# A change to a kernel

A Trainium2 kernel in raw Bass for eight cores. Each change is traced through the code before it is run; then its result is given, and at the end why.

## The inputs

From the reference program:

~~~python
kernel_name = 'mk_adaln_d1_jaxref_1024_45a2c3'
~~~

The reference program's inputs, by name, type and shape, before any split over the cores:

~~~text
L0_attn_X: float32 [8, 2048, 1024]
L0_attn_Wq: float32 [1024, 1024]
L0_attn_Wk: float32 [1024, 1024]
L0_attn_Wv: float32 [1024, 1024]
L0_attn_W_G: float32 [1024, 1024]
L0_attn_W_O: float32 [1024, 1024]
L0_ffn_W1: float32 [1024, 4096]
L0_ffn_b1: float32 [4096]
L0_ffn_quantum_phases: float32 [4096]
L0_ffn_quantum_weights_real: float32 [4096]
L0_ffn_quantum_weights_imag: float32 [4096]
L0_ffn_W2: float32 [4096, 1024]
L0_ffn_b2: float32 [1024]
L0_c: float32 [8, 1024]
L0_wmod: float32 [1024, 6144]
~~~

## The kernel

This version passes the check below. Parts that the changes do not touch are left out, as marked.

~~~python
import numpy as np
import ml_dtypes
from contextlib import ExitStack
import concourse.bass as bass
import concourse.mybir as mybir
from concourse.bass_utils import run_bass_kernel_spmd
F32 = mybir.dt.float32
BF16 = mybir.dt.bfloat16
AF = mybir.ActivationFunctionType
ALU = mybir.AluOpType
AX = mybir.AxisListType
S, D, H, DH = 2048, 1024, 8, 128
DFF = 4096
NT = 4
NHEAD = NT * H
MAGIC = 12582912.0
PI_HI = float(np.float32(3.140625))
PI_LO = float(np.float32(np.pi - 3.140625))
GAMMAS = 1.0 - np.exp2(-5.0 - np.arange(8, dtype=np.float64))
GAMMA_C = [float(g ** 128) for g in GAMMAS]
def host_constants():
    cst = {}
    cst["id_bf"] = np.eye(128, dtype=np.float32).astype(ml_dtypes.bfloat16)
    n = np.arange(128, dtype=np.float64)
    keep = (n[None, :] >= n[:, None])
    cst["keep"] = keep.astype(np.float32)
    cst["cols"] = np.concatenate(
        [np.stack([GAMMAS[h] ** (-n) for h in range(8)], axis=1),
         np.full((128, 1), 1e-5),
         np.stack([1e-6 * 128.0 * GAMMAS[h] ** (-2.0 * n) for h in range(8)], axis=1)],
        axis=1).astype(np.float32)
    return cst
STREAM = [("ca", dk) for dk in range(8)] + [("sa", dk) for dk in range(8)]
N_EARLY = len(STREAM)
STREAM += [("x", 4 + i) for i in range(12)]
N_X = len(STREAM)
STREAM += [("x2", i) for i in range(16)]
ITEM = {key: i for i, key in enumerate(STREAM)}
MODSEG = {"sa": 0, "ca": 1, "ga": 2, "sb": 3, "cb": 4, "gb": 5}
COLUMN = {key: i for i, key in enumerate([(nm, k) for nm in ("ga", "sb", "cb", "gb") for k in range(8)])}
def stream_table():
    slot, nth, behind = [], [], {}
    count, last = [0] * 8, [None] * 8
    for i in range(len(STREAM)):
        s = i % 8 if i < N_EARLY else (i - N_EARLY) % 4 if i < N_X + 8 else (i - N_X) % 2
        slot.append(s)
        nth.append(count[s])
        if last[s] is not None:
            behind[i] = last[s]
        count[s] += 1
        last[s] = i
    return slot, nth, behind
# ... lines 53 to 63 left out
    for key, slot in place.items():
# ... lines 65 to 67 left out
def xres_table():
    place = [n % 5 if n < 32 else (n - 32) % 3 for n in range(64)]
    return place, [place[:n].count(place[n]) for n in range(64)]
GT_BY_PE = [n for n in range(32) if n // 8 in (0, 3)]
GT_BY_DMA = [n for n in range(32) if n not in GT_BY_PE]
WO_ORDER = (4, 5, 0, 1, 2, 3, 6, 7)
def vg_kind(t, j):
    first, second = ("g", "v") if t == 0 else ("v", "g")
    return (first if j < 8 else second), (j % 8) // 4, j % 4
HT_STEP = [[], [], [], [], [0], [1, 2], [3, 4], [5, 6, 7]]
MOD_STEP = [[], [], [0], [1], [2, 3], [4], [5, 6], [7]]
def bank_table():
    order = [("hT", 0, dk) for dk in range(8)] + [("vg", 0, j) for j in range(16)]
    first = len(order)
# ... lines 82 to 92 left out
    for fk in range(32):
# ... lines 94 to 106 left out
    for i, key in enumerate(order):
# ... lines 108 to 111 left out
def build_program():
    nc = bass.Bass("TRN2", target_bir_lowering=False)
    X_h = nc.dram_tensor("L0_attn_X", [S, D], F32, kind="ExternalInput").ap()
    Wq_h = nc.dram_tensor("Wq_by_head", [D, D], F32, kind="ExternalInput").ap()
    Wk_h = nc.dram_tensor("Wk_by_head", [D, D], F32, kind="ExternalInput").ap()
    Wv_h = nc.dram_tensor("L0_attn_Wv", [D, D], F32, kind="ExternalInput").ap()
    Wg_h = nc.dram_tensor("L0_attn_W_G", [D, D], F32, kind="ExternalInput").ap()
    Wo_h = nc.dram_tensor("L0_attn_W_O", [D, D], F32, kind="ExternalInput").ap()
    W1_h = nc.dram_tensor("L0_ffn_W1", [D, DFF], F32, kind="ExternalInput").ap()
    W2_h = nc.dram_tensor("L0_ffn_W2", [DFF, D], F32, kind="ExternalInput").ap()
    vec_h = nc.dram_tensor("vecs", [128, 128], F32, kind="ExternalInput").ap()
    b2_h = nc.dram_tensor("L0_ffn_b2", [1, D], F32, kind="ExternalInput").ap()
    c_h = nc.dram_tensor("c_row", [1, D], F32, kind="ExternalInput").ap()
    wmT_h = nc.dram_tensor("wmod_T", [6 * D, D], F32, kind="ExternalInput").ap()
    cst_h = {}
    for name, arr in host_constants().items():
        dt = BF16 if arr.dtype == ml_dtypes.bfloat16 else F32
        cst_h[name] = nc.dram_tensor(name, list(arr.shape), dt, kind="ExternalInput").ap()
    x2_h = nc.dram_tensor("x2_scratch", [S, D], F32).ap()
    out_h = nc.dram_tensor("OUT", [S, D], F32, kind="ExternalOutput").ap()
    BASE = 16512
    def at(name, off, shape, dtype=F32):
        return nc.alloc_sbuf_tensor_at(name, shape, dtype, offset=BASE + off)
# ... lines 135 to 145 left out
    w2 = [at("w2q0", 81920, [128, 8, 1024], BF16), at("w2q1", 114688, [128, 8, 1024], BF16),
          at("w2q2", 98304, [128, 8, 1024], BF16), at("w2q3", 65536, [128, 8, 1024], BF16)]
    act = at("act", 131072, [128, 32, 512], BF16)
    A = 131072
# ... lines 150 to 176 left out
    xres = [at(f"xres{i}", 188416 + 2048 * i if i < 3 else 192512 + 2048 * i, [128, 512]) for i in range(5)]
    quant = at("quant", 188416, [128, 6, 96])
    gb = at("gb", 194560, [128, 1024])
# ... lines 180 to 183 left out
    C = 208896
# ... lines 185 to 214 left out
    def hT_of(tt):
        return hbuf[tt % 2] if tt < 4 else hT0
    slot_of, nth_of, behind = stream_table()
    row_of = row_slot_table()
    xr_of, xr_nth = xres_table()
    banks, order = bank_table()
    with ExitStack() as ctx:
        def sem(name):
            return ctx.enter_context(nc.semaphore(name))
        psum = [ctx.enter_context(nc.psum_tensor(f"pb{i}", [128, 512], F32)) for i in range(8)]
# ... lines 225 to 255 left out
        s_v = sem("s_dve_chain")
# ... lines 257 to 269 left out
        s_sc = sem("s_scores_mm")
        s_ktp = sem("s_kT_mm")
        s_mask = sem("s_scores_masked")
        s_ktm = sem("s_kT_copied")
        s_kv = sem("s_kv_mm")
        s_m3 = sem("s_m123_ready")
        s_m4 = sem("s_m4_ready")
        s_mb = sem("s_mb_cast")
        s_mp = sem("s_mp_cast")
        s_av = sem("s_av_mm")
        s_gsq = sem("s_gn_squares")
        s_gstd = sem("s_gn_std")
        s_gated = sem("s_gated_ready")
        s_xl = [sem(f"s_xres{i}_loaded") for i in range(5)]
        s_st = [sem(f"s_xres{i}_stored") for i in range(5)]
        s_nmr = sem("s_ln_offset_ready")
        s_l2v = sem("s_ln2_var_ready")
        s_l2s = sem("s_ln2_std_ready")
        s_sin = sem("s_sin_ready")
        s_act = sem("s_act_ready")
        s_outr = sem("s_out_ready")
        s_tr = [sem(f"s_hpre{c}_transposed") for c in range(4)]
        s_gtp = sem("s_gated_transposed_mm")
        s_gtc = sem("s_gated_transposed_copied")
        s_gtr = [sem(f"s_gated{i}_transposed") for i in range(3)]
        s_h2 = sem("s_h_modulated_in_place")
        def wait_full(eng, key):
            b, u = banks[key]
            eng.wait_ge(s_full[b], u + 1)
        def wait_copied(eng, key):
            b, u = banks[key]
            eng.wait_ge(s_free[b], u + 1)
        def bank(key):
            return psum[banks[key][0]]
        def sem_full(key):
            return s_full[banks[key][0]]
        def sem_copied(key):
            return s_free[banks[key][0]]
        with nc.Block("blk") as blk:
            @blk.sync
            def _(sync):
                def stored(n):
                    sync.wait_ge(s_st[xr_of[n]], 16 * (xr_nth[n] + 1))
                def issue(key):
                    kind, k = key
                    i = ITEM[key]
                    dst = slots[slot_of[i]]
                    if kind in MODSEG:
                        src = wmT_h[MODSEG[kind] * 1024 + k * 128:MODSEG[kind] * 1024 + (k + 1) * 128, :]
                    elif kind == "x":
                        src = X_h[k * 128:(k + 1) * 128, :]
                    else:
                        for e in (2 * k, 2 * k + 1):
                            stored(e)
                        src = x2_h[k * 128:(k + 1) * 128, :]
                    if i in behind:
                        sync.wait_ge(s_cons, behind[i] + 1)
                    sync.dma_start(dst[:, :], src).then_inc(s_ld[slot_of[i]], 16)
                def res_load(n):
                    e = n % 32
                    rows, cs = slice((e // 2) * 128, (e // 2 + 1) * 128), slice((e % 2) * 512, (e % 2 + 1) * 512)
                    if n >= 32:
                        stored(e)
                        src = x2_h[rows, cs]
                    else:
                        src = X_h[rows, cs]
                    sync.dma_start(xres[xr_of[n]][:, :], src).then_inc(s_xl[xr_of[n]], 16)
                def res_store(n):
                    e = n % 32
                    rows, cs = slice((e // 2) * 128, (e // 2 + 1) * 128), slice((e % 2) * 512, (e % 2 + 1) * 512)
                    if n < 32:
                        wait_copied(sync, ("wo", e // 8, e % 8))
                        dst = x2_h[rows, cs]
                    else:
                        sync.wait_ge(s_outr, e + 1)
                        dst = out_h[rows, cs]
                    sync.dma_start(dst, xres[xr_of[n]][:, :]).then_inc(s_st[xr_of[n]], 16)
                    if 5 <= n + 3 < 32:
                        stored(n - 2)
                        res_load(n + 3)
                    elif n == 31:
                        for m in (30, 31, 27):
                            stored(m)
                        sync.wait_ge(s_l2v, 16)
                        for m in range(32, 35):
                            res_load(m)
                    elif 35 <= n + 2 < 64:
                        stored(n - 1)
                        res_load(n + 2)
                def transposed(tt):
                    for c in range(4):
                        last = ("x", 4 * tt + c) if tt < 4 else ("x2", 4 * (tt - 4) + c)
                        sync.wait_ge(s_cons, ITEM[last] + 1)
                        sync.dma_start_transpose(hT_of(tt)[:, :, c * 128:(c + 1) * 128], hpre[:, c, :]
                                                 ).then_inc(s_tr[c], 16)
                def gated_transposed(n):
                    if n not in GT_BY_DMA:
                        return
                    sync.wait_ge(s_gated, n + 1)
                    if n % 8 == 0 and n >= 16:
                        wait_full(sync, ("wo", n // 8 - 2, 7))
                    sync.dma_start_transpose(
                        gT[(n // 8) % 2][:, n % 8, :].rearrange("p (c d) -> p c d", c=4),
                        gated[n % 3][:, :, :].rearrange("p c d -> p (c d)")).then_inc(s_gtr[n % 3], 16)
                def first_x(c):
                    sync.dma_start(x0[c][:, :], X_h[c * 128:(c + 1) * 128, :]).then_inc(s_x0[c], 16)
                for c in range(4):
                    first_x(c)
                for dk in range(8):
                    issue(("ca", dk))
                for dk in range(8):
                    if dk < 4:
                        sync.wait_ge(s_wg[4 + dk], 16)
                    issue(("sa", dk))
                for k in range(8):
                    if k == 4:
                        sync.wait_ge(s_x0n, 4)
                    sync.dma_start(wvf[k][:, :], Wv_h[k * 128:(k + 1) * 128, :]).then_inc(s_wvf[k], 16)
                for c in range(4):
                    sync.wait_ge(s_wqk[c // 2], 32)
                    issue(("x", 4 + c))
                sync.wait_ge(s_qdone, 1)
                for n in range(3):
                    res_load(n)
# ... lines 394 to 397 left out
                for n in range(2, 8):
                    gated_transposed(n)
                wait_full(sync, ("k", 7))
                sync.wait_ge(s_wod, 8)
                for n in (3, 4):
                    res_load(n)
# ... lines 404 to 410 left out
                for n in (14, 15):
                    gated_transposed(n)
                wait_full(sync, ("k", 15))
                transposed(3)
                for g in range(8):
                    if g >= 2:
                        gated_transposed(14 + g)
                    res_store(8 + g)
                    if g % 2 == 0:
                        issue(("x2", g // 2))
                for n in (22, 23):
                    gated_transposed(n)
                wait_full(sync, ("k", 23))
                transposed(4)
                for g in range(8):
                    if g >= 2:
                        gated_transposed(22 + g)
                    res_store(16 + g)
                    if g % 2 == 0:
                        issue(("x2", 4 + g // 2))
                for n in (30, 31):
                    gated_transposed(n)
                for g in range(8):
                    res_store(24 + g)
                for t in range(NT):
                    if 1 <= t < 3:
                        for c in range(4):
                            issue(("x2", 4 * t + 4 + c))
                    for m in range(8):
                        if t < 3 and m == 0:
                            wait_full(sync, ("w1", t, 31))
                            transposed(5 + t)
                        res_store(32 + 8 * t + m)
                for n in range(61, 64):
                    stored(n)
            @blk.gpsimd
            def _(gpsimd):
                def head_weights(h):
                    for dst, src in ((wq, Wq_h), (wk, Wk_h)):
                        gpsimd.dma_start(dst[:, h, :, :], src[h * 128:(h + 1) * 128, :]
                                         ).then_inc(s_wqk[h], 16)
                def centre_right(k):
                    gpsimd.wait_ge(s_vm, k + 1)
                    gpsimd.tensor_tensor(wv[:, k, 512:1024].rearrange("p (h d) -> p h d", h=4),
                                         wvf[k][:, 512:1024].rearrange("p (h d) -> p h d", h=4),
                                         vmean[:, k, 4:8].unsqueeze(2).to_broadcast([128, 4, 128]),
                                         ALU.add).then_inc(s_wvp, 1)
                def row_load(nm, k):
                    slot, _ = row_of[(nm, k)]
                    if nm in MODSEG:
                        src = wmT_h[MODSEG[nm] * 1024 + k * 128:MODSEG[nm] * 1024 + (k + 1) * 128, :]
                    else:
                        src = Wo_h[k * 128:(k + 1) * 128, :]
                    gpsimd.dma_start(rows[slot][:, :], src).then_inc(s_lr[slot], 16)
                def summed(nm, k):
                    gpsimd.wait_ge(s_col, COLUMN[(nm, k)] + 1)
                def w1_block(q, dk):
                    gpsimd.dma_start(w1[q][:, dk, :],
                                     W1_h[dk * 128:(dk + 1) * 128, q * 1024:(q + 1) * 1024]
                                     ).then_inc(s_w1[q], 16)
                def w2_block(q, f):
                    fk = 8 * q + f
                    gpsimd.dma_start(w2[q][:, f, :], W2_h[fk * 128:(fk + 1) * 128, :]).then_inc(s_w2[q], 16)
                gpsimd.memset(ones[:, :], 1.0).then_inc(s_ones, 1)
                gpsimd.wait_ge(s_x0[2], 16)
# ... lines 476 to 509 left out
                def hpre_free(tt):
                    for c in range(4):
                        gpsimd.wait_ge(s_tr[c], 16 * (tt - 1))
# ... lines 513 to 516 left out
                    summed("sb", k - 4)
                    row_load("sb", k)
                for k in range(8):
                    if k == 2:
                        hpre_free(3)
                    summed("sb" if k < 4 else "cb", k + 4 if k < 4 else k - 4)
                    row_load("cb", k)
                wait_full(gpsimd, ("wo", 1, 7))
                for k in range(2):
                    row_load("gb", k)
                for k in range(2, 4):
                    summed("cb", k + 2)
                    row_load("gb", k)
                for k in range(4, 8):
                    summed("gb", k - 4)
                    row_load("gb", k)
                for dk in range(8):
                    wait_full(gpsimd, ("vg", 3, 7 + dk))
                    w1_block(0, dk)
                for h in range(8):
                    wait_full(gpsimd, ("q", 24 + h))
                    w1_block(1, h)
                    w1_block(2, h)
                for h in range(8):
                    wait_full(gpsimd, ("w1", 0, h) if h > 0 else ("k", 31))
                    w1_block(3, h)
                gpsimd.wait_ge(s_gated, 32)
                for f in range(8):
                    wait_full(gpsimd, ("w1", 0, f + 8))
                    w2_block(0, f)
                for n in (28, 29):
                    gpsimd.wait_ge(s_st[xr_of[n]], 16 * (xr_nth[n] + 1))
                wait_copied(gpsimd, ("wo", 3, 6))
                gpsimd.dma_start(gbb2[:, :], b2_h.to_broadcast([128, D])).then_inc(s_b2, 16)
                gpsimd.wait_ge(s_cons, ITEM[("x2", 7)] + 1)
                for f in range(8):
                    wait_full(gpsimd, ("w1", 0, f + 16))
                    w2_block(1, f)
                wait_full(gpsimd, ("wo", 3, 7))
                for f in range(8):
                    wait_full(gpsimd, ("w1", 0, f + 24))
                    w2_block(2, f)
                for f in range(8):
                    w2_block(3, f)
            @blk.tensor
            def _(tensor):
                pos = [0]
                def take(key):
                    assert order[pos[0]] == key, (order[pos[0]], key)
                    pos[0] += 1
                    b, u = banks[key]
                    if u > 0:
                        tensor.wait_ge(s_free[b], u)
                    return psum[b]
                def transposes_h(tt, dk):
                    p = take(("hT", tt, dk))
                    if dk == 0:
                        tensor.wait_ge(s_cons, ITEM[("x", 4 * tt + 3)] + 1)
                    for c in range(4):
                        mm = tensor.matmul(p[:, c * 128:(c + 1) * 128], hpre[:, c, dk * 128:(dk + 1) * 128],
                                           id_bf[:, :], start=True, stop=True)
                    mm.then_inc(sem_full(("hT", tt, dk)), 1)
                def first_transposes():
                    p = [take(("hT", 0, dk)) for dk in range(8)]
                    for c in range(4):
                        tensor.wait_ge(s_x0n, c + 1)
                        for dk in range(8):
                            mm = tensor.matmul(p[dk][:, c * 128:(c + 1) * 128],
                                               hpre[:, c, dk * 128:(dk + 1) * 128],
                                               id_bf[:, :], start=True, stop=True)
                            if c == 3:
                                mm.then_inc(sem_full(("hT", 0, dk)), 1)
                def first_g():
                    p = [take(("vg", 0, j)) for j in range(8)]
# ... lines 591 to 604 left out
                    for j in range(8):
                        half = vg_kind(0, j)[1]
                        for dk in (6, 7):
                            mm = tensor.matmul(p[j][:, :], sa_b[:, dk, :], wg[:, dk, half * 512:(half + 1) * 512],
                                               start=False, stop=(dk == 7))
                        mm.then_inc(sem_full(("vg", 0, j)), 1)
                def first_v():
                    p = {}
                    for dk in range(8):
# ... lines 614 to 619 left out
                        for j in range(8, 16):
# ... lines 621 to 626 left out
                            if dk == 7:
                                mm.then_inc(sem_full(("vg", 0, j)), 1)
                def gate_rows(i):
                    t = 1 if i == 0 else 4
                    tensor.wait_ge(s_diag, i + 1)
                    tensor.wait_ge(s_mask, 8 * t)
                    tensor.wait_ge(s_ktm, 8 * t)
                    for half in range(2):
                        tensor.matmul(psum[3 + half][:, :], ones[:, :], diag[i][:, 4 * half:4 * half + 4, :],
                                      start=True, stop=True).then_inc(s_rowf, 1)
                def vg(t, j):
                    w, half, c = vg_kind(t, j)
                    p = take(("vg", t, j))
                    wt = wv if w == "v" else wg
                    for dk in range(8):
# ... lines 642 to 646 left out
                        mm = tensor.matmul(p[:, :], hT_of(t)[:, dk, c * 128:(c + 1) * 128],
                                           wt[:, dk, half * 512:(half + 1) * 512],
                                           start=(dk == 0), stop=(dk == 7))
                    mm.then_inc(sem_full(("vg", t, j)), 1)
                def proj(name, wt, n):
                    t, h = n // 8, n % 8
                    p = take((name, n))
                    if t == 0:
                        tensor.wait_ge(s_wqk[h], 32)
                    for dk in range(8):
                        mm = tensor.matmul(p[:, :], wt[:, h, dk, :], hT_of(t)[:, dk, :],
                                           start=(dk == 0), stop=(dk == 7))
                    mm.then_inc(sem_full((name, n)), 1)
                def skt(n):
                    q, k = qring[n % 3], kring[n % 2]
# ... lines 662 to 681 left out
                def gt(n):
                    tensor.wait_ge(s_gated, n + 1)
                    if moved[0] > 0:
                        tensor.wait_ge(s_gtc, moved[0])
                    moved[0] += 1
                    last = min(n + 2, 8 * (n // 8) + (6 if n % 8 == 4 else 7))
                    if n < 24:
                        tensor.wait_ge(s_m4, last + 1)
                    else:
                        tensor.wait_ge(s_m3, last + 1)
                    for c in range(4):
                        mm = tensor.matmul(psum[5][:, c * 128:(c + 1) * 128], gated[n % 3][:, c, :], id_bf[:, :],
                                           start=True, stop=True)
                    mm.then_inc(s_gtp, 1)
# ... lines 696 to 712 left out
                def av(n):
                    t, h = n // 8, n % 8
                    p = psum[6 + n % 2]
                    tensor.wait_ge(s_mask, n + 1)
                    tensor.wait_ge(s_mb, n + 1)
                    if t > 0:
                        tensor.wait_ge(s_mp, n - 7)
                    if n >= 2:
                        tensor.wait_ge(s_gated, n - 1)
                    for c in range(4):
                        out = p[:, c * 128:(c + 1) * 128]
                        cross = t > 0 or c > 0
                        mm = tensor.matmul(out, abuf[n % 2][:, c, :], v_sb[:, c, h * 128:(h + 1) * 128],
                                           start=True, stop=not cross)
                        if cross:
                            st = mp[:, h, :] if c == 0 else mb[:, c - 1, :]
                            mm = tensor.matmul(out, qring[n % 3][:, c, :], st, start=False, stop=True)
                    mm.then_inc(s_av, 1)
                def out_proj(t, g):
                    c, half = g // 2, g % 2
                    p = take(("wo", t, g))
                    if g == 0:
# ... lines 735 to 742 left out
                    for h in range(8):
                        mm = tensor.matmul(p[:, :], gT[t % 2][:, h, c * 128:(c + 1) * 128],
                                           wo[:, h, half * 512:(half + 1) * 512],
                                           start=(h == 0), stop=(h == 7))
                    mm.then_inc(sem_full(("wo", t, g)), 1)
                def tail(t, j):
                    n0 = 8 * t
                    if j == 0:
                        skt(n0 + 7)
                        if t == 3:
                            av(n0 + 6)
                        if n0 in GT_BY_PE:
                            gt(n0 + 4)
                    elif j == 1:
                        if t < 3:
                            av(n0 + 6)
                        kv(n0 + 7)
                    elif j == 3:
                        av(n0 + 7)
                    if j in (3, 5, 7) and n0 in GT_BY_PE:
                        gt(n0 + 4 + j // 2)
                def w2_part(p, m, fks, first, last):
                    c, half = m // 2, m % 2
                    for fk in fks:
                        mm = tensor.matmul(p[:, :], act[:, fk, c * 128:(c + 1) * 128],
                                           w2[fk // 8][:, fk % 8, half * 512:(half + 1) * 512],
                                           start=(first and fk == fks[0]), stop=(last and fk == fks[-1]))
                    return mm
                tensor.wait_ge(s_crow, 16)
                tensor.wait_ge(s_ones, 1)
                for half in range(2):
                    tensor.matmul(psum[6 + half][:, :], ones[0:1, :], c_row[:, half * 512:(half + 1) * 512],
                                  start=True, stop=True).then_inc(s_crm, 1)
                tensor.wait_ge(s_id, 16)
                tensor.wait_ge(s_silu, 2)
                first_transposes()
                first_g()
                first_v()
                for t in range(NT):
                    for j in range(16 if t > 0 else 0):
                        tail(t - 1, j)
                        if t == 1 and j == 11:
                            gate_rows(0)
                        vg(t, j)
                    for s in range(8):
                        n = 8 * t + s
                        proj("q", wq, n)
# ... lines 790 to 804 left out
                for t in range(NT):
                    for fk in range(32):
# ... lines 807 to 814 left out
                        for dk in range(8):
                            if fk == 0:
                                tensor.wait_ge(s_h2, 8 * (t + 2) + dk + 1)
                            mm = tensor.matmul(p[:, :], w1[q][:, dk, f * 128:(f + 1) * 128], hT0[:, dk, :],
                                               start=(dk == 0), stop=(dk == 7))
                        mm.then_inc(sem_full(("w1", t, fk)), 1)
                        if t == 0 and 10 <= fk < 18:
                            out_proj(3, fk - 10)
# ... lines 823 to 827 left out
                                tensor.wait_ge(s_gated, 32)
                                tensor.wait_ge(s_rowc, 4)
                    if t == 0:
                        down = []
                        for q in (0, 1):
                            tensor.wait_ge(s_w2[q], 128)
                            tensor.wait_ge(s_act, 8 * q + 8)
                            for m in range(8):
                                if q == 0:
                                    down.append(take(("w2", 0, m)))
                                w2_part(down[m], m, range(8 * q, 8 * q + 8), q == 0, False)
                        for m in range(8):
                            for q in (2, 3):
                                if m == 0:
                                    tensor.wait_ge(s_w2[q], 128)
                                    tensor.wait_ge(s_act, 8 * q + 8)
                                mm = w2_part(down[m], m, range(8 * q, 8 * q + 8), False, q == 3)
                            mm.then_inc(sem_full(("w2", 0, m)), 1)
                    else:
                        for m in range(8):
                            p = take(("w2", t, m))
                            for q in range(4):
                                if m == 0:
                                    tensor.wait_ge(s_act, 32 * t + 8 * q + 8)
                                mm = w2_part(p, m, range(8 * q, 8 * q + 8), q == 0, q == 3)
                            mm.then_inc(sem_full(("w2", t, m)), 1)
                assert pos[0] == len(order) and moved[0] == len(GT_BY_PE)
            @blk.scalar
            def _(scalar):
                def hT_copy(tt, dk):
                    key = ("hT", tt, dk)
                    wait_full(scalar, key)
                    scalar.activation(hT_of(tt)[:, dk, :], bank(key)[:, :], AF.Identity,
                                      bias=sa_c[:, dk:dk + 1], scale=ca_c[:, dk:dk + 1]
                                      ).then_inc(sem_copied(key), 1)
                def modulate(tt, dk):
                    sc, bi = (ca_c, sa_c) if tt < 4 else (cb_c, sb_c)
                    if dk == 0:
                        for c in range(4):
                            scalar.wait_ge(s_tr[c], 16 * (tt - 1))
                        if tt == 4:
                            scalar.wait_ge(s_bcol, 1)
                    scalar.activation(hT_of(tt)[:, dk, :], hT_of(tt)[:, dk, :], AF.Identity,
                                      bias=bi[:, dk:dk + 1], scale=sc[:, dk:dk + 1]).then_inc(s_h2, 1)
                def first_scale(dk):
                    scalar.wait_ge(s_ca1, dk + 1)
                    wait_copied(scalar, ("hT", 0, dk))
                    scalar.activation(hT1[:, dk, :], hT0[:, dk, :], AF.Copy, scale=ca_c[:, dk:dk + 1]
                                      ).then_inc(s_hc, 1)
                def first_modulate(dk):
                    scalar.wait_ge(s_cons, ITEM[("sa", dk)] + 1)
                    scalar.wait_ge(s_hc, dk + 1)
                    scalar.activation(hT0[:, dk, :], hT0[:, dk, :], AF.Identity,
                                      bias=sa_c[:, dk:dk + 1], scale=ca_c[:, dk:dk + 1]).then_inc(s_h0, 1)
                def centre_left(k):
                    scalar.wait_ge(s_vm, k + 1)
                    for h in range(4):
                        op = scalar.activation(wv[:, k, h * 128:(h + 1) * 128], wvf[k][:, h * 128:(h + 1) * 128],
                                               AF.Identity, bias=vmean[:, k, h:h + 1])
                    op.then_inc(s_wva, 1)
                def gate_copy(i, dst):
                    for half in range(2):
                        scalar.wait_ge(s_rowf, 2 * i + half + 1)
                        scalar.activation(dst[:, half * 512:(half + 1) * 512], psum[3 + half][:, :], AF.Copy
                                          ).then_inc(s_rowc, 1)
                def vg_copy(t, j):
                    w, half, c = vg_kind(t, j)
                    key = ("vg", t, j)
                    if t > 0 and j == 8:
                        scalar.wait_ge(s_gated, 8 * t)
                    wait_full(scalar, key)
                    dst = v_sb if w == "v" else g_sb
                    scalar.activation(dst[:, c, half * 512:(half + 1) * 512], bank(key)[:, :],
                                      AF.Copy if w == "v" else AF.Silu).then_inc(sem_copied(key), 1)
                def k_copy(n):
                    key = ("k", n)
                    wait_full(scalar, key)
                    scalar.activation(kring[n % 2][:, :, :], bank(key)[:, :], AF.Copy
                                      ).then_inc(sem_copied(key), 1)
                def gt_copy(n):
                    scalar.wait_ge(s_gtp, GT_BY_PE.index(n) + 1)
                    scalar.activation(gT[(n // 8) % 2][:, n % 8, :], psum[5][:, :], AF.Copy).then_inc(s_gtc, 1)
                def q_copy(n):
                    key = ("q", n)
                    wait_full(scalar, key)
                    scalar.activation(qring[n % 3][:, :, :], bank(key)[:, :], AF.Copy
                                      ).then_inc(sem_copied(key), 1)
                def ktm_copy(n):
                    scalar.wait_ge(s_ktp, n + 1)
                    scalar.activation(ktm[n % 2][:, :, :], psum[4][:, :], AF.Copy,
                                      scale=cols[:, n % 8:n % 8 + 1]).then_inc(s_ktm, 1)
                def squares(n):
                    p = psum[6 + n % 2]
                    scalar.wait_ge(s_av, n + 1)
                    for c in range(4):
                        op = scalar.activation(junk[:, c, :], p[:, c * 128:(c + 1) * 128], AF.Square,
                                               accum_out=ss[:, n % 2, c:c + 1])
                    op.then_inc(s_gsq, 1)
                    scalar.wait_ge(s_gsq, n + 1)
                    scalar.activation(gstd[:, n % 2, :], ss[:, n % 2, :], AF.Sqrt,
                                      bias=cols[:, 9 + n % 8:10 + n % 8], scale=1.0 / 128.0
                                      ).then_inc(s_gstd, 1)
                def m4_cast(n):
                    h = n % 8
                    scalar.wait_ge(s_m4, n + 1)
                    scalar.activation(mp[:, h, :], mst[:, h, :], AF.Copy, scale=GAMMA_C[h]
                                      ).then_inc(s_mp, 1)
                def m_cast(n):
                    scalar.wait_ge(s_m3, n + 1)
                    scalar.activation(mb[:, :, :], chain[n % 2][:, :, :], AF.Copy,
                                      scale=GAMMA_C[n % 8]).then_inc(s_mb, 1)
                def ln_std(b):
                    scalar.wait_ge(s_lnv, b)
                    scalar.activation(stdA[:, :], mvA[:, :, 1], AF.Sqrt, bias=cols[:, 8:9]
                                      ).then_inc(s_lns, 1)
                def ln2_std(t):
                    scalar.wait_ge(s_l2v, 4 * (t + 1))
                    scalar.activation(std2[:, 4 * t:4 * t + 4], mv2[:, 4 * t:4 * t + 4, 1], AF.Sqrt,
                                      bias=cols[:, 8:9]).then_inc(s_l2s, 1)
# ... lines 947 to 966 left out
                def tail_behind(t, j):
                    if j == 1 and t < 3:
                        m_cast(8 * t + 7)
                    if j in (3, 5, 7) and 8 * t in GT_BY_PE:
                        gt_copy(8 * t + 4 + j // 2)
# ... lines 972 to 976 left out
                for half in range(2):
                    scalar.wait_ge(s_crm, half + 1)
                    scalar.activation(silu_r[:, half * 512:(half + 1) * 512], psum[6 + half][:, :], AF.Silu
                                      ).then_inc(s_silu, 1)
# ... lines 981 to 1066 left out
            def _(vector):
                chained = [0]
                def after(inst):
                    chained[0] += 1
                    inst.then_inc(s_v, 1)
                    vector.wait_ge(s_v, chained[0])
                def loaded(key):
                    i = ITEM[key]
                    vector.wait_ge(s_ld[slot_of[i]], 16 * (nth_of[i] + 1))
                    return slots[slot_of[i]]
                def quantum_args():
                    x, k, r = [quant[:, i, :] for i in (0, 1, 2)]
                    th, b1 = vecs[:, 32:64], vecs[:, 0:32]
                    vector.tensor_copy(x[:, 0:32], th)
                    vector.tensor_scalar(x[:, 32:64], th, float(np.pi / 2), None, ALU.add)
                    after(vector.scalar_tensor_tensor(x[:, 64:96], b1, 0.1, th, ALU.mult, ALU.add))
                    after(vector.tensor_scalar(k, x, float(1.0 / np.pi), MAGIC, ALU.mult, ALU.add))
                    after(vector.tensor_scalar(k, k, MAGIC, None, ALU.subtract))
                    after(vector.scalar_tensor_tensor(r, k, -PI_HI, x, ALU.mult, ALU.add))
                    after(vector.scalar_tensor_tensor(r, k, -PI_LO, r, ALU.mult, ALU.add))
                    vector.sem_inc(s_qarg, 1)
                def quantum_signs():
                    k, r, p, sg = [quant[:, i, :] for i in (1, 2, 3, 5)]
                    after(vector.tensor_scalar(p, k, 0.5, MAGIC, ALU.mult, ALU.add))
                    after(vector.tensor_scalar(p, p, MAGIC, None, ALU.subtract))
                    after(vector.scalar_tensor_tensor(p, p, -2.0, k, ALU.mult, ALU.add))
                    after(vector.scalar_tensor_tensor(p, p, -2.0, p, ALU.mult, ALU.mult))
                    after(vector.tensor_scalar(sg, p, 1.0, None, ALU.add))
                    vector.tensor_copy(be_c[:, :], r[:, 64:96])
                def quantum_amplitude():
                    sc, sg = quant[:, 4, :], quant[:, 5, :]
                    wr, wi = vecs[:, 64:96], vecs[:, 96:128]
                    vector.wait_ge(s_qsin, 1)
                    after(vector.tensor_mul(sc[:, 0:64], sc[:, 0:64], sg[:, 0:64]))
                    vector.tensor_mul(sc[:, 0:32], sc[:, 0:32], wi)
                    after(vector.tensor_mul(sc[:, 32:64], sc[:, 32:64], wr))
                    after(vector.tensor_add(sc[:, 0:32], sc[:, 0:32], sc[:, 32:64]))
                    after(vector.scalar_tensor_tensor(sc[:, 0:32], sc[:, 0:32], 0.1, wi, ALU.mult, ALU.mult))
                    after(vector.tensor_mul(ap_c[:, :], sc[:, 0:32], sg[:, 64:96]))
                    vector.sem_inc(s_qdone, 1)
                def ln_stats(srcs, part=range(4)):
                    for c in part:
                        x = srcs(c)
                        vector.bn_stats(st6[:, c, 0, :], x[:, 0:512])
                        op = vector.bn_stats(st6[:, c, 1, :], x[:, 512:1024])
                    if 3 not in part:
                        return
                    after(op)
                    for c in range(4):
                        op = vector.bn_aggr(mvA[:, c, :], st6[:, c, :, :])
                    op.then_inc(s_lnv, 1)
                def ln_normalise(b, srcs, used, part=range(4)):
                    if 0 in part:
                        vector.wait_ge(s_lns, b)
                        after(vector.reciprocal(rstdA[:, :], stdA[:, :]))
                        if b <= 2:
                            wait_full(vector, ("hT", b - 1, 7))
                    for c in part:
                        if b == 3:
                            vector.wait_ge(s_tr[c], 16)
                        vector.tensor_scalar(hpre[:, c, :], srcs(c)[:, :], mvA[:, c, 0:1], rstdA[:, c:c + 1],
                                             ALU.subtract, ALU.mult).then_inc(used, 1)
                def ln2_reciprocal(t):
                    vector.wait_ge(s_l2s, t + 1)
                    after(vector.reciprocal(rstd2[:, 4 * t:4 * t + 4], std2[:, 4 * t:4 * t + 4]))
                def ln2_normalise(t, c):
                    i = 4 * t + c
                    vector.wait_ge(s_tr[c], 16 * (t + 2))
                    x = loaded(("x2", i))
                    vector.tensor_scalar(hpre[:, c, :], x[:, :], mv2[:, i, 0:1], rstd2[:, i:i + 1],
                                         ALU.subtract, ALU.mult).then_inc(s_cons, 1)
                def first_stats(c):
                    vector.wait_ge(s_x0[c], 16)
                    vector.bn_stats(st6[:, c, 0, :], x0[c][:, 0:512])
                    after(vector.bn_stats(st6[:, c, 1, :], x0[c][:, 512:1024]))
                    after(vector.bn_aggr(mvA[:, c, :], st6[:, c, :, :]))
                    vector.sem_inc(s_x0v, 1)
                def first_normalise(c):
                    vector.wait_ge(s_x0s, c + 1)
                    after(vector.reciprocal(rstdA[:, c:c + 1], stdA[:, c:c + 1]))
                    vector.tensor_scalar(hpre[:, c, :], x0[c][:, :], mvA[:, c, 0:1], rstdA[:, c:c + 1],
                                         ALU.subtract, ALU.mult).then_inc(s_x0n, 1)
                def first_column(name, dk, dst):
                    x = loaded((name, dk))
                    vector.scalar_tensor_tensor(x[:, :], x[:, :], 1.0, silu_r[:, :], ALU.mult, ALU.mult,
                                                accum_out=dst[:, dk:dk + 1]).then_inc(s_cons, 1)
                    vector.wait_ge(s_cons, ITEM[(name, dk)] + 1)
                def scale_column(dk):
                    first_column("ca", dk, ca_c)
                    vector.tensor_scalar(ca_c[:, dk:dk + 1], ca_c[:, dk:dk + 1], 1.0, None, ALU.add
                                         ).then_inc(s_ca1, 1)
                def shift_column(dk):
                    x = loaded(("sa", dk))
                    vector.scalar_tensor_tensor(x[:, :], x[:, :], 1.0, silu_r[:, :], ALU.mult, ALU.mult,
                                                accum_out=sa_c[:, dk:dk + 1]).then_inc(s_cons, 1)
                def row_loaded(nm, k):
                    slot, nth = row_of[(nm, k)]
                    vector.wait_ge(s_lr[slot], 16 * (nth + 1))
                    return rows[slot]
                def mod_column(nm, k, dst):
                    x = row_loaded(nm, k)
                    vector.scalar_tensor_tensor(x[:, :], x[:, :], 1.0, silu_r[:, :], ALU.mult, ALU.mult,
                                                accum_out=dst[:, k:k + 1]).then_inc(s_col, 1)
                def clamp_column(nm, col, dg):
                    vector.wait_ge(s_col, COLUMN[(nm, 7)] + 1)
                    after(vector.tensor_scalar(sgn_c[:, :], col[:, :], 0.0, 0.5, ALU.is_ge, ALU.subtract))
                    after(vector.scalar_tensor_tensor(col[:, :], col[:, :], 2.0, sgn_c[:, :], ALU.mult, ALU.mult))
                    after(vector.tensor_scalar(col[:, :], col[:, :], 0.25, 2.0, ALU.max, ALU.mult))
                    after(vector.tensor_mul(col[:, :], sgn_c[:, :], col[:, :]))
                    vector.tensor_mul(dg[:, :, :], id_bf[:, :].unsqueeze(1).to_broadcast([128, 8, 128]),
                                      col[:, :].unsqueeze(2).to_broadcast([128, 8, 128])).then_inc(s_diag, 1)
                def wo_scale(k):
                    x = row_loaded("wo", k)
                    vector.tensor_mul(wo[:, k, :], x[:, :], ga[:, :]).then_inc(s_wod, 1)
                def wv_means(k):
                    mean = vmean[:, k, :]
                    vector.wait_ge(s_wvf[k], 16)
                    after(vector.tensor_reduce(mean, wvf[k][:, :].rearrange("p (h d) -> p h d", h=8),
                                               AX.X, ALU.add))
                    vector.tensor_scalar(mean, mean, -1.0 / 128.0, None, ALU.mult).then_inc(s_vm, 1)
                def centre_left(k):
                    vector.wait_ge(s_vm, k + 1)
                    vector.tensor_add(wv[:, k, 0:512].rearrange("p (h d) -> p h d", h=4),
                                      wvf[k][:, 0:512].rearrange("p (h d) -> p h d", h=4),
                                      vmean[:, k, 0:4].unsqueeze(2).to_broadcast([128, 4, 128])
                                      ).then_inc(s_wvl, 1)
                def first_v_copy(j):
                    key = ("vg", 0, j)
                    _, half, c = vg_kind(0, j)
                    wait_full(vector, key)
                    vector.tensor_copy(v_sb[:, c, half * 512:(half + 1) * 512], bank(key)[:, :]
                                       ).then_inc(sem_copied(key), 1)
                def q_copy(n):
                    key = ("q", n)
                    wait_full(vector, key)
                    vector.tensor_copy(qring[n % 3][:, :, :],
                                       bank(key)[:, :].rearrange("p (c d) -> p c d", c=4)
                                       ).then_inc(sem_copied(key), 1)
                def mask(n):
                    h = n % 8
                    vector.wait_ge(s_sc, n + 1)
                    vector.tensor_mul(abuf[n % 2][:, :, :],
                                      psum[3][:, :].rearrange("p (c d) -> p c d", c=4),
                                      maskg[:, h, :].unsqueeze(1).to_broadcast([128, 4, 128])
                                      ).then_inc(s_mask, 1)
# ... lines 1212 to 1251 left out
                def residual(t, g):
                    key, n = ("wo", t, g), 8 * t + g
                    xr = xres[xr_of[n]]
                    wait_full(vector, key)
                    vector.wait_ge(s_xl[xr_of[n]], 16 * (xr_nth[n] + 1))
                    vector.tensor_add(xr[:, :], bank(key)[:, :], xr[:, :]).then_inc(sem_copied(key), 1)
                    wait_copied(vector, key)
                    op = vector.bn_stats(st6w[:, g % 2, :], xr[:, :])
                    if g % 2 == 1:
                        after(op)
                        vector.bn_aggr(mv2[:, 4 * t + g // 2, :], st6w[:, :, :]).then_inc(s_l2v, 1)
                def tail(t, j):
                    n0 = 8 * t
                    if j == 0:
                        mask(n0 + 7)
                        if t >= 1:
                            ln2_reciprocal(t - 1)
                    elif j == 1:
                        states(n0 + 7)
                        gate(n0 + 6)
                    elif j == 3:
                        gate(n0 + 7)
                def from_stream(t):
                    return lambda c: loaded(("x", 4 * t + c))
                def in_slots(t):
                    return lambda c: slots[slot_of[ITEM[("x", 4 * t + c)]]]
# ... lines 1278 to 1301 left out
                for t in range(NT):
# ... lines 1303 to 1336 left out
                    for s in range(8):
# ... lines 1338 to 1361 left out
                        if t == 3 and s in (0, 1, 3, 5):
                            mod_column("gb", 4 + (s + 1) // 2, gb_c)
                for t in range(NT):
                    if t == 2:
                        ln2_reciprocal(3)
                    for fk in range(32):
                        key, n = ("w1", t, fk), 32 * t + fk
                        if t == 0:
                            tail(3, fk)
                        tb = t_b[n % 2]
                        if n >= 2:
                            vector.wait_ge(s_act, n - 1)
                        vector.wait_ge(s_sin, n + 1)
                        vector.scalar_tensor_tensor(tb[:, :], u_b[n % 2][:, :], ap_c[:, fk:fk + 1],
                                                    bank(key)[:, :], ALU.mult, ALU.add
                                                    ).then_inc(sem_copied(key), 1)
                        wait_copied(vector, key)
                        vector.tensor_scalar(act[:, fk, :], tb[:, :], b1_c[:, fk:fk + 1], 0.0,
                                             ALU.add, ALU.max).then_inc(s_act, 1)
                        if t == 0 and 10 <= fk < 18:
                            residual(3, fk - 10)
                        if t == 0 and fk == 4:
                            clamp_column("gb", gb_c, diag[1])
                        if t == 0 and 5 <= fk < 9:
                            ln2_normalise(1, fk - 5)
                        if t == 0 and fk == 27:
                            vector.wait_ge(s_b2, 16)
                            vector.wait_ge(s_rowc, 4)
                            vector.tensor_mul(gbb2[:, :], gbb2[:, :], gb[:, :]).then_inc(s_gbb2, 1)
                        if 1 <= t < 3 and fk in (20, 22, 24, 26):
                            ln2_normalise(t + 1, (fk - 20) // 2)
                    for m in range(8):
                        key, e = ("w2", t, m), 8 * t + m
                        n, cs = 32 + e, slice((m % 2) * 512, (m % 2 + 1) * 512)
                        tb, xr = t_b[m % 2], xres[xr_of[n]]
                        if e == 0:
                            vector.wait_ge(s_gbb2, 1)
                        vector.wait_ge(s_xl[xr_of[n]], 16 * (xr_nth[n] + 1))
                        after(vector.tensor_add(xr[:, :], xr[:, :], gbb2[:, cs]))
                        wait_full(vector, key)
                        vector.tensor_mul(tb[:, :], bank(key)[:, :], gb[:, cs]).then_inc(sem_copied(key), 1)
                        wait_copied(vector, key)
                        vector.tensor_add(xr[:, :], xr[:, :], tb[:, :]).then_inc(s_outr, 1)
    return nc
_CACHED = {}
def kernel(**inputs):
    nc = _CACHED.get("nc")
    if nc is None:
        nc = build_program()
        _CACHED["nc"] = nc
    cst = host_constants()
    def f32(k):
        return np.ascontiguousarray(np.asarray(inputs[k]))
    def columns(a, n):
        return np.asarray(a).reshape(n, 128).T
    X, Cc = f32("L0_attn_X"), f32("L0_c")
    base = {}
    for k in ["L0_attn_Wv", "L0_attn_W_G", "L0_attn_W_O", "L0_ffn_W1", "L0_ffn_W2"]:
        base[k] = f32(k)
    for k in ["Wq", "Wk"]:
        w = f32("L0_attn_" + k).reshape(8, 128, 8, 128).transpose(2, 1, 0, 3)
# ... lines 1423 to 1440 left out
~~~

## The check

Each version is built for the chip and then run in the instruction-level simulator with its race detector on. The run must end, and the outputs must be finite and agree with the reference within bounds. A version can fail by a data race, a semaphore race, a deadlock, NaN or inf, wrong values, a read of memory that it has not written, or a refusal by the build. The simulator fills memory that was never written with NaN and refuses most reads of bytes that still belong to an earlier tile. The race detector takes semaphore waits and drains, with what follows from them, as order. Queue order serves between TensorE's matmuls and transposes, except in the row-tile case below; on another engine it does not order a compute instruction's write after an earlier compute instruction's read, whatever the distance. It also counts as data races, when nothing orders them, two engines on one PSUM bank and 32-partition quadrant, reads included; two matmuls from different row tiles of one tiling mode into one bank and quadrant; and two Pool instructions in which different Q7 cores both read or both write the same 16 partitions, the cores being counted from each operand's start partition. A wait on an engine's compute instruction covers its earlier compute instructions. Most reads of SBUF or PSUM bytes last written under another tensor's name are refused, padding included.

## Change 1, to the kernel above

~~~diff
--- before.py
+++ after.py
@@ -288,6 +288,7 @@
         s_sin = sem("s_sin_ready")
         s_act = sem("s_act_ready")
         s_outr = sem("s_out_ready")
+        s_half = sem("s_last_tile_left_half_mm")
         s_tr = [sem(f"s_hpre{c}_transposed") for c in range(4)]
         s_gtp = sem("s_gated_transposed_mm")
         s_gtc = sem("s_gated_transposed_copied")
@@ -436,13 +437,18 @@
                     if 1 <= t < 3:
                         for c in range(4):
                             issue(("x2", 4 * t + 4 + c))
-                    for m in range(8):
+                    for m in range(8 if t < 3 else 7):
                         if t < 3 and m == 0:
                             wait_full(sync, ("w1", t, 31))
                             transposed(5 + t)
                         res_store(32 + 8 * t + m)
-                for n in range(61, 64):
+                for i in range(2):
+                    sync.wait_ge(s_outr, 32 + i)
+                    sync.dma_start(out_h[1920:2048, 512 + 256 * i:768 + 256 * i],
+                                   xres[xr_of[63]][:, 256 * i:256 * i + 256]).then_inc(s_st[xr_of[63]], 16)
+                for n in (61, 62):
                     stored(n)
+                sync.wait_ge(s_st[xr_of[63]], 16 * (xr_nth[63] + 2))
             @blk.gpsimd
             def _(gpsimd):
                 def head_weights(h):
@@ -535,8 +541,8 @@
                     w1_block(0, dk)
                 for h in range(8):
                     wait_full(gpsimd, ("q", 24 + h))
-                    w1_block(1, h)
-                    w1_block(2, h)
+                    for b in (2 * h, 2 * h + 1):
+                        w1_block(1 + b // 8, b % 8)
                 for h in range(8):
                     wait_full(gpsimd, ("w1", 0, h) if h > 0 else ("k", 31))
                     w1_block(3, h)
@@ -761,11 +767,11 @@
                         av(n0 + 7)
                     if j in (3, 5, 7) and n0 in GT_BY_PE:
                         gt(n0 + 4 + j // 2)
-                def w2_part(p, m, fks, first, last):
+                def w2_part(p, m, fks, first, last, lo=0, hi=512):
                     c, half = m // 2, m % 2
                     for fk in fks:
-                        mm = tensor.matmul(p[:, :], act[:, fk, c * 128:(c + 1) * 128],
-                                           w2[fk // 8][:, fk % 8, half * 512:(half + 1) * 512],
+                        mm = tensor.matmul(p[:, lo:hi], act[:, fk, c * 128:(c + 1) * 128],
+                                           w2[fk // 8][:, fk % 8, half * 512 + lo:half * 512 + hi],
                                            start=(first and fk == fks[0]), stop=(last and fk == fks[-1]))
                     return mm
                 tensor.wait_ge(s_crow, 16)
@@ -846,6 +852,10 @@
                     else:
                         for m in range(8):
                             p = take(("w2", t, m))
+                            if t == 3 and m == 7:
+                                w2_part(p, m, range(32), True, True, 0, 256).then_inc(s_half, 1)
+                                w2_part(p, m, range(32), True, True, 256, 512).then_inc(sem_full(("w2", t, m)), 1)
+                                continue
                             for q in range(4):
                                 if m == 0:
                                     tensor.wait_ge(s_act, 32 * t + 8 * q + 8)
@@ -1398,6 +1408,17 @@
                             vector.wait_ge(s_gbb2, 1)
                         vector.wait_ge(s_xl[xr_of[n]], 16 * (xr_nth[n] + 1))
                         after(vector.tensor_add(xr[:, :], xr[:, :], gbb2[:, cs]))
+                        if e == 31:
+                            for i in range(2):
+                                ps = slice(256 * i, 256 * i + 256)
+                                if i == 0:
+                                    vector.wait_ge(s_half, 1)
+                                else:
+                                    wait_full(vector, key)
+                                after(vector.tensor_mul(tb[:, ps], bank(key)[:, ps],
+                                                        gb[:, 512 + 256 * i:768 + 256 * i]))
+                                vector.tensor_add(xr[:, ps], xr[:, ps], tb[:, ps]).then_inc(s_outr, 1)
+                            continue
                         wait_full(vector, key)
                         vector.tensor_mul(tb[:, :], bank(key)[:, :], gb[:, cs]).then_inc(sem_copied(key), 1)
                         wait_copied(vector, key)
~~~

### Trace

1. Hunks in order.
- `s_half = sem("s_last_tile_left_half_mm")`: one new semaphore.
- Sync, final stores: for t = 3, `res_store` runs for m 0..6 only. The store of n = 63 becomes two 256-column DMAs after `s_outr` 32 and 33, and the tail wait becomes `16 * (xr_nth[63] + 2)`.
- Gpsimd: W1 blocks of quarters 1 and 2 are issued in the order q1 dk 0..7, then q2 dk 0..7, two per `wait_full(gpsimd, ("q", 24 + h))`.
- Tensor `w2_part`: new column bounds `lo`, `hi`, with defaults 0 and 512.
- Tensor, t = 3, m = 7: two groups of 32 matmuls into columns 0..255 and 256..511 of one bank. The first increments `s_half`, the second increments `sem_full`.
- Vector, e = 31: two half passes of multiply and add, each raising `s_outr`. There is no increment of `sem_copied(key)`.

2. `s_half`. Its only increment is on the last matmul of the left group, and its only wait is `vector.wait_ge(s_half, 1)`. One increment meets one wait value, and the increment is attached to the engine instruction. The semaphore itself is sound.

3. Final stores. Does `s_outr` reach 32 and 33? Elements e = 0..30 raise it once each, giving 31. Element 31 raises it twice, giving 32 after the left add and 33 after the right. The two sync waits match these values one by one, and `res_store(62)` has already waited for 31.
- Slot: `xres_table` gives n = 63 the place 31 % 3 = 1, n = 62 the place 0 and n = 61 the place 2. `res_store(61)` still reaches `35 <= n + 2 < 64` with n + 2 = 63, so `stored(60)` and `res_load(63)` are issued as before.
- Range: e = 31 covers rows 1920..2047 and columns 512..1023. The two DMAs write columns 512..767 and 768..1023, from slot bytes 0..1023 and 1024..2047. These cover the tile exactly.

4. Can the shared store semaphore be met by a mixture? Slot 1 stands at `16 * xr_nth[63]` after `stored(60)`, and both new stores add 16. The Trainium skill's page on DMA warns that two DMAs in flight on one semaphore can meet an intermediate wait early. Here the only wait left is for the full sum, `16 * (xr_nth[63] + 2)`, which needs every increment of both. No intermediate value is waited on.

5. Does the first store read bytes that Vector is still writing? The store of half 0 reads `xr[:, 0:256]` after the left add completes. The right pass writes `xr[:, 256:512]` only. The bytes are disjoint, and the second store waits for 33.

6. Gpsimd order. For h = 0 the blocks are b = 0, 1: q1 dk 0 and 1. For h = 3 they are b = 6, 7: q1 dk 6 and 7. For h = 4 they are q2 dk 0 and 1, and for h = 7 they are q2 dk 6 and 7. All 16 blocks are issued, and `s_w1[1]` and `s_w1[2]` each still collect 128. Against the old order, q1 dk 1 moves from the wait on q 25 to that on q 24, and dk 7 moves from q 31 to q 27. Blocks of q2 never move earlier: dk is issued at h = 4 + dk // 2, which is at least dk for 0..7. Whether the earlier q1 blocks land on bytes still read by `wq` or `wk` depends on the placements in left-out lines 135 to 145. That question stays open and carries no weight in the verdict.

7. `w2_part` defaults. With lo = 0 and hi = 512 the operands are `p[:, 0:512]` and `half * 512:half * 512 + 512`, as before. For m = 7, half = 1, so the calls read w2 columns 512..767 and 768..1023. Each moving operand is 256 wide and the output is 1 KiB of one bank, both legal.

8. Removed waits at t = 3, m = 7. The `s_act` waits sit under `if m == 0`, and at t = 3 they are reached at m = 0 for 104, 112, 120 and 128. Tensor has therefore passed them before m = 7. `take` still runs, so the bank's earlier user is waited for.

9. Does the second group's `start` damage the first? The first matmul of the right group clears the written-bits over the bank and quadrants. The Trainium skill's page on PSUM says bits are cleared and data is not. The left group is complete by then, having stopped at fk = 31, so its sums stay. The right columns are overwritten and then accumulated. The values would be right.

10. Vector, t = 3, m = 7: hazards on `tb`. `t_b[1]` was last read by the add of m = 5. Before the new multiply comes `after(vector.tensor_add(xr..., gbb2...))`, and a wait on an engine's compute instruction covers its earlier compute instructions, so that read is over. Each multiply is followed by `after`, so each add reads a finished product. The dropped `sem_copied(key)` increment would be missed only by a later user of that bank. The printed program issues no `take` after this, and `stored` uses another semaphore.

11. What orders Vector's left read against Tensor's right writes? Tensor executes:
`w2_part(p, m, range(32), True, True, 0, 256).then_inc(s_half, 1)`
`w2_part(p, m, range(32), True, True, 256, 512).then_inc(sem_full(("w2", t, m)), 1)`
with no wait between them. Vector executes `vector.wait_ge(s_half, 1)` and then `vector.tensor_mul(tb[:, ps], bank(key)[:, ps], ...)` with `ps` = 0..255. The wait orders the left matmuls before the read. Nothing makes the 32 right matmuls wait for that read, and Vector does not wait for `sem_full` until i = 1.

12. Are these in different banks? `p` is `psum[b]` from `take(("w2", 3, 7))`, and `bank(key)` is `psum[banks[key][0]]` for the same key. It is one tensor `[128, 512]` F32, 2048 bytes per partition, hence one whole bank. Whatever bank the left-out `bank_table` lines choose, both sides use the same one. Both sides also cover all 128 partitions, so all four quadrants coincide.

13. Do disjoint columns excuse it? The Trainium skill's PSUM page says two engines on one bank and quadrant collide even at disjoint columns. The check names the same case as a data race, reads included. The suspicion of step 11 therefore stands: the left `tensor_mul` and the right group are unordered accesses to one bank. They overlap in time too, because the increment fires as the left group ends and 32 matmuls of 256 columns follow.

14. Ranking. The bank conflict at the last tile follows from printed lines alone and is present on every schedule. The W1 reordering might raise an earlier fault, but its layout is not visible; such a fault would most likely also be an unordered overwrite. The build has no visible ground for refusal, the waits all have their increments, and the values would be finite and right. The forecast is a data race, between Tensor's writes to columns 256..511 and Vector's read of columns 0..255 in the bank of `("w2", 3, 7)`.

Verdict before the run: it fails with a data race (chance of passing: 3 in 100).

### Result

The version failed with a data race.

~~~text
PsumBankConflict: PSUM bank conflict (core 0): DVE READ(pb0) and the earlier PE WRITE(pb0) both use PSUM bank 0, partitions 0-31, and nothing orders them: the earlier instruction is PE instruction #4171 and engine DVE is only synchronized with PE instructions through #4150.
Prior Instruction I-6007 :  PE Matmult out=[dt.float32@pb0_set+256:[[512, 128], [1, 256]]] in=[dt.bfloat16@w2q2_63_set+4864:[[8192, 128], [1, 256]], dt.bfloat16@act_65_set+10624:[[16384, 128], [1, 128]]] start_tensor_calc=False stop_tensor_calc=False tile_size=(128, 128) tile_position=(0, 0) 
Current Instruction I-9403 : DVE TensorTensor out=[dt.float32@t1_132_set:[[512, 128], [1, 256]]] in=[dt.float32@pb0_set:[[512, 128], [1, 256]], dt.float32@gb_126_set+512:[[1024, 128], [1, 256]]] op=AluOpType.mult  update:S[s_dve_chain]++1
~~~

## Trying a fix

Steps 11 to 13 found this. On `pb0`, PE #4150 ends the left group. #4171 is the 21st right matmul: fk = 20, as act offset 20 * 512 + 384 = 10624 confirms. It is unordered with the e = 31 half multiply. Another, released bank must take the right half.

~~~diff
--- before.py
+++ after.py
@@ -307,4 +307,6 @@
         def sem_copied(key):
             return s_free[banks[key][0]]
+        right_bank = (banks[("w2", NT - 1, 7)][0] + 1) % 8
+        right_uses = 1 + max(banks[key][1] for key in order if banks[key][0] == right_bank)
         with nc.Block("blk") as blk:
             @blk.sync
@@ -855,5 +857,7 @@
                             if t == 3 and m == 7:
                                 w2_part(p, m, range(32), True, True, 0, 256).then_inc(s_half, 1)
-                                w2_part(p, m, range(32), True, True, 256, 512).then_inc(sem_full(("w2", t, m)), 1)
+                                tensor.wait_ge(s_free[right_bank], right_uses)
+                                w2_part(psum[right_bank], m, range(32), True, True, 256, 512
+                                        ).then_inc(sem_full(("w2", t, m)), 1)
                                 continue
                             for q in range(4):
@@ -1416,5 +1420,6 @@
                                 else:
                                     wait_full(vector, key)
-                                after(vector.tensor_mul(tb[:, ps], bank(key)[:, ps],
+                                half_bank = bank(key) if i == 0 else psum[right_bank]
+                                after(vector.tensor_mul(tb[:, ps], half_bank[:, ps],
                                                         gb[:, 512 + 256 * i:768 + 256 * i]))
                                 vector.tensor_add(xr[:, ps], xr[:, ps], tb[:, ps]).then_inc(s_outr, 1)
~~~

The left multiply reads `pb0` while the right group writes `pb1`, so they no longer share a bank. Tensor first waits until every listed use of `pb1` is released; no later use exists, and Vector can release them without the right group. The risks are a count in the left-out `bank_table` that differs from the releases, and the W1 reordering, which likely would have been reported earlier had it been wrong. Chance of passing: 92 in 100.

The patched version passed the check.

The pass confirms that a second bank, waited for through `s_free` and read by Vector at i = 1, removes the conflict. The patch cures the fault and keeps the early left half. The right group gains one wait, on the listed uses of `right_bank`. That these count every release rests on left-out lines and is borne out only by the pass. The W1 order was not tested alone, and the patched version was not run on a chip.

## Why change 1 failed

The rule is that two engines must not touch one PSUM bank and 32-partition quadrant without order, even at disjoint columns. The Trainium skill's PSUM page states it, and the check enforces it. In the earlier kernel `wait_full(vector, key)` came after every matmul of the tile. A chip would be harmed too: the same page measures an error status and wrong data for colliding reads.

The trace in hindsight. Steps 11 to 13 decided it, and they hold.

Step 6 left open whether the earlier W1 blocks land on bytes still read, its layout lines being left out. The patched version keeps that order, so the check finds no fault there. The same pass covers the shared store semaphore of step 4 and the missing `sem_copied` increment of step 10.

To carry over. When a matmul output is split so that another engine reads the first part early, check that the later part goes to another PSUM bank, or to other 32-partition quadrants of the same bank, or waits for that read; separate columns of one bank and quadrant do not suffice.
